# A change to a kernel

A Trainium2 kernel in raw Bass. Each change is traced through the code before it is run; then its result is given, and at the end why.

## The inputs

From the reference program:

~~~python
kernel_name = 'mk_adj_resnorm_d4_adj_r2_609c71'
~~~

The reference program's inputs, by name, type and shape:

~~~text
x: float32 [4096, 64]
adj: float32 [4096, 4096]
L0_gnn_W: float32 [2, 128, 64]
L1_gnn_W: float32 [64, 64]
L1_gnn_b: float32 [64]
L2_gnn_weight: float32 [4, 64, 64]
L3_gnn_W: float32 [64, 64]
L3_gnn_att_self: float32 [8, 8]
L3_gnn_att_neigh: float32 [8, 8]
L3_gnn_bias: float32 [8, 8]
~~~

## The kernel

This version passes the check below. Parts that the changes do not touch are left out, as marked.

~~~python
from contextlib import ExitStack
import concourse.bass as bass
from concourse import mybir
F32 = mybir.dt.float32
U32 = mybir.dt.uint32
I32 = mybir.dt.int32
ALU = mybir.AluOpType
ACT = mybir.ActivationFunctionType
X = mybir.AxisListType.X
P = 128
QUAD = 32
N, F = 4096, 64
H, D = 8, 8
BLOCKS = N // P
PANELS = 8
PB = BLOCKS // PANELS
PANEL = N // PANELS
QUARTERS = 4
TILE = PB * PANEL
TILES = 4
TURN_BANKS, MORE_BANKS = 3, 4
RING = 10
SLOTS = RING + TILES
SEGMENTS = PANELS
CUTS = 3
WIDE = 8
LAST_NORMS = [range(0, 8), range(8, 16), range(16, 24), range(24, 32)]
EPS = 1e-5
NEG = -1e10
HOP1, HOP2, PULL, COLUMN, BELOW, CHEB1, CHEB2, CHEB3 = range(8)
# ... lines 31 to 43 stand in the diff
        return [i] + list(range(i))
    if stage == CHEB3:
        return list(range(i, PANELS))
    return [i] + list(range(PANELS - 1, i, -1))
def is_fused(stage, i, k):
    return k < i if stage in (HOP1, CHEB2) else stage == CHEB1 and k > i
AGAIN = {0: (2, 3), 1: (2, 3), 2: (3,), 3: (3,)}
def is_early(i, k):
    return k // 2 not in AGAIN.get(i, ())
def is_again(i, k):
    return not is_early(i, k)
def is_turned(stage, i, k):
    return stage == HOP1 or stage == HOP2 and is_again(i, k)
def is_kept(stage, i, k):
# ... lines 58 to 83 stand in the diff
    return [k for k in (2 * c, 2 * c + 1) if k >= first]
def sequence():
    seq = squares(HOP1)
    for p, square in enumerate(HOP2_LIST):
# ... lines 88 to 96 stand in the diff
PULL_LIST = [s for s in SEQUENCE if s[0] in (PULL, COLUMN)]
PULL_NO = {s: n for n, s in enumerate(PULL_LIST)}
MULT_LIST = [s for s in SEQUENCE if s not in PULL_NO]
MULT_NO = {s: n for n, s in enumerate(MULT_LIST)}
TURN_LIST = [s for s in MULT_LIST if s[0] in (HOP1, HOP2) and is_turned(*s)]
TURN_NO = {s: n for n, s in enumerate(TURN_LIST)}
SCAN_NO = {s: n for n, s in enumerate(squares(HOP1))}
def last_scan(load):
    if len(load) == 4 and load[0] == HOP1:
        return max(SCAN_NO[HOP1, load[1], k] for k in (2 * load[2], 2 * load[2] + 1))
    return SCAN_NO.get(load)
def is_paired(stage, i, k):
    return stage == HOP1 and (i > 0 or k > 3) or stage == HOP2 and is_again(i, k)
HELD_TO = 5
def is_swapped(k, r):
# ... lines 112 to 123 stand in the diff
        return [load for r in pair(i + 1, c)
                for load in (halves(COLUMN, r, i // 2) if is_swapped(i, r) else [(BELOW, i, r)])]
    return [item]
# ... lines 127 to 166 stand in the diff
        for _ in range(PB):
            use = len(of)
            bank = use % (MORE_BANKS if square[0] == HOP1 else TURN_BANKS)
            of.append(bank)
            free.append(last.get(bank, -1) + 1)
            last[bank] = use
    return of, free
TURN_BANK, TURN_FREE = turn_banks()
def saves():
    count, of = [0] * TILES, {}
    for square in TURN_LIST:
        count[tile_slot(square)] += is_kept(*square)
        of[square] = count[tile_slot(square)]
    return of
SAVES = saves()
# ... lines 182 to 188 stand in the diff
        if stage not in (PULL, COLUMN, BELOW):
            to = far if is_far(stage, i, c) else near
            if (stage, i) not in to:
                to.append((stage, i))
    return {key: n for n, key in enumerate(near)}, {key: n for n, key in enumerate(far)}
NEAR_NO, FAR_NO = sum_order()
SENT = [s for s in SEQUENCE if s[0] == PULL]
SENT_NO = {s: n for n, s in enumerate(SENT)}
BROUGHT = [s for s in SEQUENCE if s[0] == BELOW]
BROUGHT_NO = {s: n for n, s in enumerate(BROUGHT)}
FIRST_BELOWS = len(belows(6) + belows(5) + belows(4))
LAST_OF = {}
for _square in MULT_LIST:
    LAST_OF[_square if _square[0] == BELOW else _square[:2] + (is_far(*_square),)] = MULT_NO[_square]
SUMS = [(stage, i) for stage in (HOP1, HOP2, CHEB1, CHEB2, CHEB3) for i in ROW_ORDER[stage]]
SUM_NO = {key: n for n, key in enumerate(SUMS)}
SUM_ROWS = {HOP1: "hop1", HOP2: "hop2", CHEB1: "t1", CHEB2: "t2", CHEB3: "f3"}
SUMMED_NO = {key: n for n, key in enumerate(s for s in SUMS if s[0] != CHEB3 or s[1])}
def bank_order():
    rows, flips = [], []
    for i in ROW_ORDER[HOP1]:
        flips.append(("x0", i))
# ... lines 211 to 217 stand in the diff
            flips.append(("x1", i))
    rows.append(("hop2", ROW_ORDER[HOP2][-1]))
    rows += [("pulled", k) for k in Y2_ORDER]
    for i in ROW_ORDER[CHEB1]:
        if i < PANELS - 1:
            rows.append(("t1", i + 1))
        flips.append(("y2", i))
    rows.append(("t1", 0))
    rows += [("t2", i) for i in ROW_ORDER[CHEB2]]
# ... lines 227 to 230 left out
    return {key: n for n, key in enumerate(rows)}, {key: n for n, key in enumerate(flips)}
ROWS_NO, FLIP_NO = bank_order()
CUT_PANELS = [(CHEB1, i) for i in (4, 3, 2, 1, 0)] + [(CHEB2, i) for i in range(2, PANELS)]
CUTS_WITH = {key: range(n * CUTS, min(BLOCKS, (n + 1) * CUTS)) for n, key in enumerate(CUT_PANELS)}
FLIP_YS = [key for key in FLIP_NO if key[0] == "y3"]
FLIP_STAGE = {"x0": HOP1, "x1": HOP2, "y2": CHEB1}
# ... lines 237 to 246 left out
def build(nc, x, adj, w_hop, w_gcn, b_gcn, w_cheb, w_gat, att_self, att_neigh, b_gat, out):
    ctx = ExitStack()
    with ctx:
# ... lines 250 to 260 left out
        shared = sb("shared", [P, QUARTERS, PANEL])
        low = sb("low", [P, PANELS, PANEL])
        below = sb("below", [P, QUARTERS, PANEL])
# ... lines 264 to 312 left out
        pe_near = ps("pe_near", [P, PANEL])
        pe_far = ps("pe_far", [P, PANEL])
# ... lines 315 to 327 left out
        multiplied = sem("multiplied")
        pulled = sem("pulled")
        halved = sem("halved")
        near_taken = sem("near_taken")
        far_taken = sem("far_taken")
# ... lines 333 to 380 left out
        def bank_of(item):
            if item[0] == PULL:
                return (pe_far, pe_more)[SENT_NO[item] % 2]
            if item[0] == COLUMN:
                return pe_turn[item[1] % 2]
            n = BROUGHT_NO[item]
            return (pe_near, pe_turn[2], pe_far, pe_more)[n if n < FIRST_BELOWS else n % 2]
        def turn_bank(use):
            return (pe_turn + [pe_more])[TURN_BANK[use]]
        def swap_bank(b):
            return (pe_far, pe_more, pe_turn[1], pe_turn[0])[b]
# ... lines 392 to 399 left out
            return pairs[:, :, 0, 0:2, :]
        def side(i):
            return slice(F * (i % 2), F * (i % 2) + F)
        def slot_of(s):
            return arena[:, s * TILE:(s + 1) * TILE].rearrange("p (m n) -> p m n", m=PB)
        def lying(square, m):
# ... lines 406 to 414 stand in the diff
        def half_of(stage, i):
            return half_sums[:, SUM_NO[stage, i] % 2, :]
        def sum_side(stage, i):
            if stage == CHEB1:
                return side(i)
            return slice(0, F) if stage == HOP1 else slice(F, P)
        def flip_side(stage, i):
            return slice(F, P) if sum_side(stage, i).start == 0 else slice(0, F)
        def unnormed_of(i):
            return second_hop[:, :, :] if ROW_ORDER[CHEB3].index(i) % 2 else spare[:, 0, :, :]
        def feats_bank(i):
            if i == ROW_ORDER[CHEB3][-1]:
                return pe_turn[0][:, :].rearrange("p (b n) -> p b n", b=PB)
            return pe_rows
        def flip_y_of(key):
            return flipped_y[:, FLIP_YS.index(key) % 2, :]
        def await_sums(eng, stage, i):
            n = SUM_NO[stage, i]
            if n >= 2:
                before, j = SUMS[n - 2]
                eng.wait_ge(rows_filled, ROWS_NO[SUM_ROWS[before], j] + 1)
        def await_flips(eng, key):
            n = FLIP_YS.index(key)
# ... lines 438 to 456 left out
        def _(sp):
            def await_slot(square):
                gone = AFTER[square]
                if gone is None:
                    return
                if gone[0] == "tile":
                    sp.wait_ge(multiplied, MULT_NO[gone[1]] + 1)
                    sp.wait_ge(stored[tile_slot(gone[1])], 16 * SAVES[gone[1]])
                    return
                user = LOAD_LAST[gone][1]
# ... lines 467 to 470 left out
                else:
                    sp.wait_ge(multiplied, MULT_NO[user] + 1)
                if last_scan(gone) is not None:
                    sp.wait_ge(scanned, last_scan(gone) + 1)
            def load(square):
                await_slot(square)
                if len(square) == 4:
                    _, i, c, half = square
                    rows, two = i * PANEL + half * (PANEL // 2), 2 * PANEL
                    sp.dma_start(arena[:, SLOT[square] * TILE:(SLOT[square] + 1) * TILE].rearrange("p (m n) -> p m n", m=PB // 2),
                                 adj[rows:rows + PANEL // 2, c * two:(c + 1) * two].rearrange("(m p) j -> p m j", p=P))\
                        .then_inc(loaded[SLOT[square]], 16)
                    return
                stage, i, k = square
                if stage == HOP1:
                    source = adj[i * PANEL:(i + 1) * PANEL, k * PANEL:(k + 1) * PANEL]
                else:
                    r, c = (k, i) if stage == BELOW else (i, k)
                    by = kept_by(r, c)
                    sp.wait_ge(stored[tile_slot(by)], 16 * SAVES[by])
                    sp.dma_start(slot_of(SLOT[square]).rearrange("p m n -> p (m n)"), turned_dram[r, c])\
                        .then_inc(loaded[SLOT[square]], 16)
                    return
                sp.dma_start(slot_of(SLOT[square]), source.rearrange("(m p) j -> p m j", p=P))\
                    .then_inc(loaded[SLOT[square]], 16)
            load(LOAD_LIST[0])
            for n, square in enumerate(LOAD_LIST[1:]):
                load(square)
                if n < PANELS:
                    sp.dma_start(rows_of(x0, n), rows_of(x_rows, n)).then_inc(x_loaded[n], 16)
            for n, i in enumerate(ROW_ORDER[CHEB3]):
# ... lines 502 to 527 left out
        def _(pool):
            for source, w, k in wb_loads:
                for half in range(2):
                    pool.dma_start(wb[F * half:F * half + F, w:w + k, F * half:F * half + F], source)\
# ... lines 532 to 534 left out
            for i, count in enumerate((heads_read, probs_ready, probs_turned, probs_copied)):
                pool.memset(lead[:, 2, i:i + 1], 0.0).then_inc(count, 1)
# ... lines 537 to 558 left out
        def _(pe):
            seen = set()
            passed = {"rows": 0, "flips": 0}
            def have(square):
                if square not in seen:
                    seen.add(square)
                    pe.wait_ge(loaded[SLOT[square]], 16 * LOADS[square])
            def turn(place):
# ... lines 567 to 570 left out
                for load in loads_of(square):
                    have(load)
                for b in range(PB):
                    use = PB * n + b
                    need(pe, evacuated, TURN_FREE[use])
                    for m in range(PB):
                        ins = pe.transpose(turn_bank(use)[:, m * P:(m + 1) * P],
                                           lying(square, m)[:, b * P:(b + 1) * P], ident[:, :])
# ... lines 579 to 585 stand in the diff
                stage, i, k = square
                both, far = is_fused(*square), is_far(*square)
                mates = [c for c in columns(stage, i) if is_far(stage, i, c) == far]
                first, last = k == mates[0], k == mates[-1]
                bank = pe_far if far else pe_near
                if first and far:
                    need(pe, far_taken, FAR_NO[stage, i])
                elif first:
                    need(pe, near_taken, NEAR_NO[stage, i])
                for b in range(PB):
# ... lines 596 to 598 left out
                    if both:
                        ins = pe.matmul(bank[:, :], vectors[:, k * PB + b, slot:slot + 2, :].rearrange("p a f -> p (a f)"),
                                        tile, start=(first and b == 0), stop=(last and b == PB - 1))
                    else:
                        ins = pe.matmul(bank[side(b), :], vectors[:, k * PB + b, slot, :], tile,
                                        start=(first and b < 2), stop=(last and b >= 2))
                ins.then_inc(multiplied, 1)
            def multiply_below(item):
                _, k, c = item
                held = pair(k + 1, c)
                n, bank = BROUGHT_NO[item], bank_of(item)
                if n == 0:
                    pe.wait_ge(near_taken, NEAR_NO[CHEB1, PANELS - 1])
# ... lines 612 to 614 left out
                for b in range(PB):
                    for r in held:
                        if is_swapped(k, r):
                            tile = lying((COLUMN, r, k), b)
                            pe.wait_ge(swapped_back, PB * SWAPS.index((k, r)) + b + 1)
                        else:
                            have((BELOW, k, r))
                            tile = slot_of(SLOT[BELOW, k, r])[:, b, :]
                        lone = len(held) == 1
                        ins = pe.matmul(bank[side(b if lone else r), :], vectors[:, k * PB + b, 0, :], tile,
                                        start=(b <= lone), stop=(b >= PB - 1 - lone))
                ins.then_inc(multiplied, 1)
# ... lines 627 to 629 left out
            def pull_row(i):
                pe.wait_ge(z_ready, ROW_ORDER[HOP2].index(i) + 1)
                for item in pulls(i):
                    n, bank = SENT_NO[item], bank_of(item)
                    if n == 0:
                        pe.wait_ge(far_taken, FAR_NO[CHEB1, PANELS - 2])
                        pe.wait_ge(evacuated, PB * PANELS * PANELS)
                    need(pe, sent_taken, n - 1)
                    for load in loads_of(item):
                        have(load)
                    for m in range(PB):
# ... lines 641 to 653 stand in the diff
                    for load in loads_of(item):
                        have(load)
# ... lines 656 to 662 stand in the diff
                passed["rows"] += 1
                need(pe, rows_taken, ROWS_NO[key])
            def next_flip(key):
                assert FLIP_NO[key] == passed["flips"], key
                passed["flips"] += 1
                need(pe, flip_taken, FLIP_NO[key])
            def flip(key, source, i):
                next_flip(key)
# ... lines 671 to 681 left out
            def hop1_rows(i):
# ... lines 683 to 686 left out
                pe.wait_ge(summed, SUMMED_NO[HOP1, i] + 1)
                project(F, [(sums_of(HOP1, i), stack[:, S_H1, :])])
            for i in ROW_ORDER[HOP1]:
                for at, k in enumerate(columns(HOP1, i)):
                    turn(MULT_NO[HOP1, i, k] + 1)
# ... lines 692 to 695 left out
                    multiply((HOP1, i, k), 0)
                    if at == 0:
                        flip(("x0", i), x0, i)
                    if at == 1 and i:
                        hop1_rows(i - 1)
            def hop2_rows(i):
                next_rows(("hop2", i))
                pe.wait_ge(flip_taken, FLIP_NO["x1", i] + 1)
                pe.wait_ge(summed, SUMMED_NO[HOP2, i] + 1)
                project(F, [(sums_of(HOP2, i), stack[:, S_H2, :])])
            for p, (_, i, k) in enumerate(HOP2_LIST):
                turn(MULT_NO[HOP2, i, k] + 1)
# ... lines 708 to 714 stand in the diff
                if k == columns(HOP2, i)[0]:
# ... lines 716 to 724 stand in the diff
                if k >= PANELS - 2:
                    pe.wait_ge(sent_taken, len(SENT))
                    project(F, [(pulled_acc[:, k // 2, :], weights)])
                else:
                    pe.wait_ge(pull_joined, QUARTERS - 1 - k // 2)
                    project(F, [(pulled_sums[:, k // 2, :], weights)])
            def below_rows(k, swaps=()):
                pe.wait_ge(y2_ready, Y2_ORDER.index(k) + 1)
                for at, item in enumerate(belows(k)):
                    multiply_below(item)
                    for n in swaps[at:at + 1]:
                        swap(n)
            def swap(n):
                k, r = SWAPS[n]
                for b in range(PB):
                    if n:
                        pe.wait_ge(swapped_back, PB * (n - 1) + b + 1)
                    elif b < 2:
                        pe.wait_ge(brought_taken, FIRST_BELOWS)
                    else:
                        pe.wait_ge(column_taken, QUARTERS - 1)
                    for m in range(PB):
                        ins = pe.transpose(swap_bank(b)[:, m * P:(m + 1) * P],
# ... lines 748 to 764 stand in the diff
            below_rows(4)
            swap(0)
            pulled_rows(1)
            below_rows(3, (1, 2))
            pulled_rows(0)
            below_rows(2, (3, 4, 5))
# ... lines 771 to 773 left out
            def t1_rows(i):
                next_rows(("t1", i))
                pe.wait_ge(flip_taken, FLIP_NO["y2", i] + 1)
                pe.wait_ge(summed, SUMMED_NO[CHEB1, i] + 1)
                project(P, [(sums_of(CHEB1, i), stack_wide[:, S_ODD if i % 2 else S_EVEN, :])])
            pe.wait_ge(brought_taken, len(BROUGHT))
            for i in ROW_ORDER[CHEB1]:
                for at, k in enumerate(columns(CHEB1, i)):
                    if k == i + 1:
                        pe.wait_ge(t1_ready, PANELS - k)
                    multiply((CHEB1, i, k), 0)
                    if at == 0:
# ... lines 786 to 796 left out
            for i in ROW_ORDER[CHEB2]:
                for at, k in enumerate(columns(CHEB2, i)):
# ... lines 799 to 801 left out
                    if at == 0 and i:
                        t2_rows(i - 1)
            def filter3(i):
                next_rows(("f3", i))
                if i:
                    pe.wait_ge(summed, SUMMED_NO[CHEB3, i] + 1)
                if is_far(CHEB3, i, i):
                    pe.wait_ge(far_taken, FAR_NO[CHEB3, i] + 1)
                else:
                    pe.wait_ge(near_taken, NEAR_NO[CHEB3, i] + 1)
                project(F, [(sums_of(CHEB3, i), stack[:, S_C3, :])])
# ... lines 813 to 819 left out
            def feats_of(i):
                if i == ROW_ORDER[CHEB3][-1]:
# ... lines 822 to 831 left out
            for p in CHEB3_STEPS:
                if p < len(CHEB3_LIST):
# ... lines 834 to 836 left out
                    multiply((CHEB3, i, k), 2)
# ... lines 838 to 847 left out
            with pe.If(one == 0):
# ... lines 849 to 853 left out
                for g in range(2):
                    with pe.Fori(0, BLOCKS) as b:
                        pe.wait_ge(heads_read, b + (g * BLOCKS + 1))
                        for h in range(4):
                            first = 4 * BLOCKS * g + h
                            pe.wait_ge(probs_ready, b * 4 + (first + 2))
                            for c in range(9):
                                if c < 8:
                                    if c >= 2:
                                        pe.wait_ge(probs_copied, b * 32 + (8 * first + c))
                                    else:
                                        pe.wait_ge(probs_copied, b * 32 + (8 * first + 1))
# ... lines 866 to 869 left out
                                if c >= 1:
                                    pe.wait_ge(probs_copied, b * 32 + (8 * first + c + 1))
                                    for t in range(4):
                                        j = 4 * (c - 1) + t
                                        head = (4 * g + h) * D
                                        ins = pe.matmul(pe_near[:, h * D:(h + 1) * D],
# ... lines 876 to 881 left out
        def _(act):
            act.wait_ge(consts_ready, P // QUAD)
            act.activation(neg_max[:, 0:1], ident[:, 0:1], ACT.Copy)
            def save(n):
                square = TURN_LIST[n]
                if is_kept(*square):
                    _, i, k = square
                    act.wait_ge(evacuated, PB * n + PB)
                    act.dma_start(turned_dram[i, k], tile_of(square).rearrange("p b n -> p (b n)"))\
                        .then_inc(stored[tile_slot(square)], 16)
            def evacuate(place):
                square = MULT_LIST[place]
                if square not in TURN_NO:
                    return
                n = TURN_NO[square]
                if n >= TILES:
# ... lines 898 to 903 stand in the diff
                    total = deg_part[:, square[1], square[2] * PB + b:square[2] * PB + b + 1]
                    act.activation(tile_of(square)[:, b, :], turn_bank(use)[:, :], ACT.Copy,
                                   accum_out=total if square[0] == HOP1 else None).then_inc(evacuated, 1)
                    if b == 1 and n:
                        save(n - 1)
            def take_near(stage, i):
                act.wait_ge(multiplied, LAST_OF[stage, i, False] + 1)
                await_sums(act, stage, i)
                act.activation(sums_of(stage, i), pe_near[:, :], ACT.Copy).then_inc(near_taken, 1)
            def take_third(i):
                far = is_far(CHEB3, i, i)
                half = slice(0, F) if i else slice(0, P)
                act.wait_ge(multiplied, LAST_OF[CHEB3, i, far] + 1)
                await_sums(act, CHEB3, i)
# ... lines 918 to 929 stand in the diff
                act.wait_ge(multiplied, LAST_OF[stage, i, False] + 1)
                await_sums(act, stage, i)
                act.activation(sums_of(stage, i)[half, :], pe_near[half, :], ACT.Copy).then_inc(halved, 1)
            def take_flip(name, i):
                stage = FLIP_STAGE[name]
                half = flip_side(stage, i)
                act.wait_ge(flip_filled, FLIP_NO[name, i] + 1)
                await_sums(act, stage, i)
                act.activation(sums_of(stage, i)[half, :], pe_flip[0:F, :], ACT.Copy).then_inc(flip_taken, 1)
            def take_rows(key, to, function):
                act.wait_ge(rows_filled, ROWS_NO[key] + 1)
                act.activation(to, pe_rows[:, :, 0:F], function).then_inc(rows_taken, 1)
            evacuate(0)
            for i in ROW_ORDER[HOP1]:
                for at, k in enumerate(columns(HOP1, i)):
                    evacuate(MULT_NO[HOP1, i, k] + 1)
                    if at == 0:
                        take_flip("x0", i)
                    if k == [c for c in columns(HOP1, i) if c >= i][-1]:
                        take_halves(HOP1, i)
                    if at == 1 and i:
                        take_rows(("hop1", i - 1), rows_of(x1, i - 1), ACT.Tanh)
                if i:
                    act.wait_ge(multiplied, LAST_OF[HOP1, i, True] + 1)
                    act.activation(low[:, i, :], pe_far[:, :], ACT.Copy).then_inc(far_taken, 1)
            def tanh_hop2(i):
                need(act, hop_taken, ROW_ORDER[HOP2].index(i))
# ... lines 957 to 963 stand in the diff
                if k == columns(HOP2, i)[0]:
                    take_flip("x1", i)
                if p == HOP2_END[i]:
                    take_halves(HOP2, i)
                if MULT_LIST[MULT_NO[HOP2, i, k]] == TURN_LIST[-1]:
                    save(len(TURN_LIST) - 1)
            tanh_hop2(ROW_ORDER[HOP2][-1])
            def take_column(c):
                act.wait_ge(pulled, PULL_NO[column_pulls(c)[-1]] + 1)
                act.activation(pulled_sums[:, c, :], pe_turn[c % 2][:, :], ACT.Copy).then_inc(column_taken, 1)
            for c in (2, 1, 0):
                take_column(c)
            for n, (k, r) in enumerate(SWAPS):
                act.wait_ge(swapped, PB * (n + 1))
                for b in range(PB):
                    act.activation(lying((COLUMN, r, k), b), swap_bank(b)[:, :], ACT.Copy).then_inc(swapped_back, 1)
            for i in ROW_ORDER[CHEB1]:
                take_side(CHEB1, i)
                take_flip("y2", i)
            act.wait_ge(centered, 1)
            act.activation(gat_w[:, :, :].rearrange("p h w -> p (h w)"), pe_turn[0][:, 0:2 * (F + 2 * H)], ACT.Copy)\
                .then_inc(center_taken, 1)
            for i in ROW_ORDER[CHEB2]:
                take_near(CHEB2, i)
            for p in CHEB3_STEPS:
                for j in cheb3_due(p, 0):
                    take_third(j)
                for j in cheb3_due(p, Y3_AFTER):
                    key = ("y3", j)
                    act.wait_ge(flip_filled, FLIP_NO[key] + 1)
                    await_flips(act, key)
                    act.activation(flip_y_of(key), pe_flip[:, 0:PANEL // 2], ACT.Copy).then_inc(flip_taken, 1)
            act.wait_ge(verdict_ready, 1)
            one = act.value_load(onehot[0:1, 0:1], min_val=0, max_val=1)
            with act.If(one == 0):
                for g in range(2):
                    with act.Fori(0, BLOCKS) as b:
                        for h in range(4):
                            first = 4 * BLOCKS * g + h
                            act.wait_ge(scores_ready, b * 4 + first + 1)
                            act.wait_ge(probs_turned, b * 32 + (8 * first + 1))
                            act.activation(probs(), scores(), ACT.Exp, bias=neg_max[:, h:h + 1],
                                           accum_out=weight_sum[:, h:h + 1]).then_inc(probs_ready, 1)
                            for c in range(8):
                                act.wait_ge(probs_turned, b * 32 + (8 * first + c + 2))
                                act.activation(low[:, c % TILES, :], pe_turn[c % 2][:, :], ACT.Copy)\
# ... lines 1010 to 1012 left out
        def _(dve):
            links = {"before": 0, "here": 0}
# ... lines 1015 to 1019 left out
            def join():
                count = links["before"] + links["here"]
                if loop:
                    var, start, per = loop[0]
                    count = var * per + (count - start * per)
                dve.wait_ge(vec, count)
# ... lines 1026 to 1028 left out
            def enter(var, start, per):
                links["before"] += links["here"]
                links["here"] = 0
                loop.append((var, start, per))
            def leave(turns):
                per = loop.pop()[2]
                assert links["here"] == per, f"a turn of the loop has {links['here']} links, not {per}"
                links["before"] += per * turns
# ... lines 1037 to 1043 left out
            def wide(a, count):
                return a.unsqueeze(2).to_broadcast([P, count, F])
            def for_all(i, count):
                return per_row[:, i, :].unsqueeze(1).to_broadcast([P, count, F])
            def work_of(count, room=spare):
                return room[:, 0, 0:count, :]
            def norm(count, to, room=spare):
                work, square = work_of(count, room), room[:, 1, 0:count, :]
                total = rowsum[:, 0:count]
                link(dve.tensor_reduce(total, work, X, ALU.add))
                link(dve.scalar_tensor_tensor(work, wide(total, count), -1.0 / F, work, ALU.mult, ALU.add))
                link(dve.tensor_tensor(square, work, work, ALU.mult))
                link(dve.tensor_reduce(total, square, X, ALU.add))
                v = root_x[:, 0:count]
                link(dve.tensor_scalar(v, total, 1.0 / F, EPS, ALU.mult, ALU.add))
                inverse_root(root_y[:, 0:count], v, root_t[:, 0:count])
                scale = wide(root_y[:, 0:count], count)
# ... lines 1061 to 1063 left out
            def scan(square):
                _, i, k = square
                for load in loads_of(square):
                    dve.wait_ge(loaded[SLOT[load]], 16 * LOADS[load])
# ... lines 1068 to 1095 left out
            for half in range(2):
                dve.memset(wb[F * half:F * half + F, 0:10, F - F * half:2 * F - F * half], 0.0)\
                    .then_inc(weights_zeroed, 1)
            def stack_weights():
# ... lines 1100 to 1112 left out
                for h in range(2):
                    half = side(h)
                    weights = wb[half, W_GAT, half]
                    mark(dve.tensor_copy(gat_w[half, h, 0:F], weights))
                    for s in range(2):
                        mark(dve.tensor_tensor(spare[half, 0, s, :], weights, per_row[half, 1 + s, :], ALU.mult))
                join()
                for h in range(2):
                    half = side(h)
                    link(dve.tensor_reduce(gat_w[half, h, F:F + 2 * H].rearrange("p (s h) -> p s h", s=2),
                                           spare[half, 0, 0:2, :].rearrange("p s (h d) -> p s h d", h=H), X, ALU.add))
                link(dve.memset(center[:, :], 0.0))
                for h in range(2):
                    mark(dve.memset(center[side(h), side(h)], -1.0 / F))
                join()
                dve.tensor_tensor(center[:, :], center[:, :], ident[:, :], ALU.add).then_inc(stack_ready, 1)
            def add_halves(stage, i):
# ... lines 1130 to 1136 stand in the diff
                    dve.wait_ge(far_taken, FAR_NO[HOP1, i] + 1)
                    ins = dve.tensor_tensor(to, to, low[half, i, :], ALU.add)
                ins.then_inc(summed, 1)
            for square in squares(HOP1):
                scan(square)
                if SCAN_NO[square] == 0:
                    stack_weights()
                    dve.wait_ge(consts_zeroed, 3)
                if square[2] == columns(HOP1, square[1])[1] and square[1]:
                    add_halves(HOP1, square[1] - 1)
                    name_cuts(square[1] - 1)
            add_halves(HOP1, PANELS - 1)
            def find_degrees():
                dve.wait_ge(evacuated, PB * TURN_NO[squares(HOP1)[-1]] + PB)
# ... lines 1151 to 1156 left out
            def norm_hop2(i):
                n = ROW_ORDER[HOP2].index(i)
# ... lines 1159 to 1166 left out
            def add_pulled(i):
                for item in pulls(i):
# ... lines 1169 to 1173 left out
            for p in range(len(HOP2_LIST)):
                for i in hop2_due(p, "rows"):
                    if i not in EARLY_SUMS.values():
                        add_halves(HOP2, i)
                    if i in EARLY_SUMS:
                        add_halves(HOP2, EARLY_SUMS[i])
# ... lines 1180 to 1184 left out
            last = ROW_ORDER[HOP2][-1]
            add_halves(HOP2, last)
            for i in late_pulls():
                add_pulled(i)
            norm_hop2(last)
            add_pulled(last)
            def join_pulled(c):
                dve.wait_ge(column_taken, QUARTERS - 1 - c)
# ... lines 1193 to 1195 left out
            def norm_pulled(k):
                dve.wait_ge(rows_filled, ROWS_NO["pulled", k] + 1)
                need(dve, y2_ready, Y2_ORDER.index(k))
# ... lines 1199 to 1204 left out
            def add_below(k):
                for item in belows(k):
                    dve.wait_ge(multiplied, LAST_OF[item] + 1)
                    need(dve, brought_taken, BROUGHT_NO[item])
                    lone = len(pair(k + 1, item[2])) == 1
                    half = slice(F if lone else 0, P)
                    to = below[half, item[2], :]
                    if lone:
                        link(dve.tensor_tensor(to, bank_of(item)[0:F, :], to, ALU.add))
                    dve.tensor_tensor(to, bank_of(item)[half, :], to, ALU.add).then_inc(brought_taken, 1)
# ... lines 1215 to 1254 left out
            def add_side(i):
                half, other = sum_side(CHEB1, i), flip_side(CHEB1, i)
                to = sums_of(CHEB1, i)[half, :]
                dve.wait_ge(halved, SUM_NO[CHEB1, i] + 1)
                dve.tensor_tensor(to, pe_near[other, :], to, ALU.add).then_inc(near_taken, 1)
                dve.wait_ge(near_taken, NEAR_NO[CHEB1, i] + 1)
                if i:
                    ins = dve.tensor_tensor(to, to, below[half, i // 2, :], ALU.add)
# ... lines 1263 to 1266 left out
            def add_low(i):
                dve.wait_ge(near_taken, NEAR_NO[CHEB2, i] + 1)
                to = sums_of(CHEB2, i)[F:P, :]
                return dve.tensor_tensor(to, to, low[F:P, i, :], ALU.add)
            def add_far(stage, i):
                dve.wait_ge(near_taken, NEAR_NO[stage, i] + 1)
                dve.wait_ge(multiplied, LAST_OF[stage, i, True] + 1)
                to = sums_of(stage, i)[sum_side(stage, i) if stage == CHEB1 else slice(0, F), :]
                dve.tensor_tensor(to, pe_far[0:F, :], to, ALU.add).then_inc(summed, 1)
                dve.tensor_copy(low[F:P, i, :], pe_far[F:P, :]).then_inc(far_taken, 1)
            for i in ROW_ORDER[CHEB1]:
# ... lines 1278 to 1280 left out
                read_cuts(CHEB1, i)
                if i < PANELS - 1:
                    add_far(CHEB1, i)
# ... lines 1284 to 1291 left out
            for i in ROW_ORDER[CHEB2]:
# ... lines 1293 to 1301 left out
            def norm_filtered(i):
                n = ROW_ORDER[CHEB3].index(i)
                dve.wait_ge(rows_filled, ROWS_NO["f3", i] + 1)
                dve.wait_ge(rows_taken, ROWS_NO["t2", i] + 1)
                if n >= 2:
                    dve.wait_ge(flip_filled, FLIP_NO["y3", ROW_ORDER[CHEB3][n - 2]] + 1)
# ... lines 1308 to 1324 left out
            def sum_third(i):
                far = is_far(CHEB3, i, i)
                dve.wait_ge(multiplied, LAST_OF[CHEB3, i, far] + 1)
                await_sums(dve, CHEB3, i)
                dve.tensor_tensor(sums_of(CHEB3, i)[F:P, :], (pe_far if far else pe_near)[F:P, :], low[F:P, i, :], ALU.add)\
# ... lines 1330 to 1350 left out
            dve.wait_ge(rows_taken, ROWS_NO["feats", ROW_ORDER[CHEB3][-1]] + 1)
            scale_y3(ROW_ORDER[CHEB3][-1])
# ... lines 1353 to 1363 left out
            def last_norm(n):
# ... lines 1365 to 1367 left out
                rows, count = slice(blocks[0], blocks[-1] + 1), len(blocks)
                work = work_of(count, wide_spare)
                link(dve.tensor_tensor(work, attended[:, rows, :], for_all(3, count), ALU.add))
                link(dve.scalar_tensor_tensor(two_by_two(work), two_by_two(work), 0.0, y3_of(rows), ALU.max, ALU.add))
                norm(count, normed_out[:, rows, :], wide_spare).then_inc(out_ready, 1)
            taken = links["before"] + links["here"]
# ... lines 1374 to 1378 left out
            with dve.Else():
# ... lines 1380 to 1383 left out
                for g in range(2):
                    dve.wait_ge(neigh_loaded, 64 * (g + 1))
                    with dve.Fori(0, BLOCKS) as b:
# ... lines 1387 to 1390 left out
                        for h in range(4):
                            head = 4 * g + h
                            first = 4 * BLOCKS * g + h
                            dve.wait_ge(probs_ready, b * 4 + (first + 1))
# ... lines 1395 to 1431 left out
~~~

## The check

Each version is built for the chip and then run in the instruction-level simulator with its race detector on. The run must end, and the outputs must be finite and agree with the reference within bounds. A version can fail by a data race, a semaphore race, a deadlock, NaN or inf, wrong values, a read of memory that it has not written, or a refusal by the build. The simulator fills memory that was never written with NaN and refuses most reads of bytes that still belong to an earlier tile.

## Change 1, to the kernel above

~~~diff
--- before.py
+++ after.py
@@ -31,13 +31,15 @@
 W_H1A, W_H1X, W_H2A, W_H2X, W_GCN, W_C0, W_C1, W_C2, W_C3, W_GAT = range(10)
 S_H1, S_H2, S_ONE, S_C3 = range(4)
 S_EVEN, S_ODD, S_C2 = range(3)
-ROW_ORDER = {HOP1: range(PANELS), HOP2: (0, 7, 1, 6, 2, 5, 3, 4), CHEB1: range(PANELS - 1, -1, -1),
+ROW_ORDER = {HOP1: range(PANELS), HOP2: (7, 4, 0, 5, 1, 6, 2, 3), CHEB1: range(PANELS - 1, -1, -1),
              CHEB2: range(PANELS), CHEB3: (1, 7, 0, 6, 5, 2, 4, 3)}
 def columns(stage, i):
     if stage == HOP1:
         if i % 2 == 0:
             return list(range(i, PANELS)) + list(range(i))
         return list(range(i + 1, PANELS)) + list(range(i - 1)) + [i, i - 1]
+    if stage == HOP2 and i == 4:
+        return list(range(i, PANELS))
     if stage == HOP2:
         return sorted(range(PANELS - 1, i - 1, -1), key=lambda k: is_again(i, k))
     if stage == CHEB2:
@@ -58,26 +60,27 @@
     return k < i or is_early(i, k) if stage == HOP1 else not is_early(i, k)
 def squares(stage):
     return [(stage, i, k) for i in ROW_ORDER[stage] for k in columns(stage, i)]
-HOP2_LIST = squares(HOP2)
+HOP2_LIST = squares(HOP2)[1:PANELS - 4] + squares(HOP2)[:1] + squares(HOP2)[PANELS - 4:]
+LAST_ROWS_AT = 1
 HOP2_END = {i: max(p for p, s in enumerate(HOP2_LIST) if s[1] == i) for i in range(PANELS)}
 ROWS_AFTER = 2
-PULL_AFTER = {0: 7, 7: 7, 1: 6, 6: 7, 2: 6, 5: 7, 3: 6}
+PULL_AFTER = {7: 4, 4: 7, 0: 7, 5: 7, 1: 6, 6: 7, 2: 7}
 CHEB3_LIST = squares(CHEB3)
 CHEB3_END = {i: max(p for p, s in enumerate(CHEB3_LIST) if s[1] == i) for i in range(PANELS)}
 Y3_AFTER, FEATS_AFTER = 5, 6
 def hop2_due(p, what):
     after = {i: ROWS_AFTER for i in PULL_AFTER} if what == "rows" else PULL_AFTER
     return [i for i in ROW_ORDER[HOP2][:-1] if HOP2_END[i] + after[i] == p]
-EARLY_SUMS = {0: 7, 1: 6}
+EARLY_SUMS = {7: 4, 1: 6}
 def late_pulls():
     return [i for i in ROW_ORDER[HOP2][:-1] if HOP2_END[i] + PULL_AFTER[i] >= len(HOP2_LIST)]
 def cheb3_due(p, after):
     return [i for i in ROW_ORDER[CHEB3] if CHEB3_END[i] + after == p]
 CHEB3_STEPS = range(len(CHEB3_LIST) + FEATS_AFTER)
 def pulls(i):
-    return [(PULL, i, c) for c in range(QUARTERS - 1, i // 2 - 1, -1)]
+    return [(PULL, i, c) for c in range(QUARTERS - 1, (i // 2 if i < PANELS - 1 else 0) - 1, -1)]
 def column_pulls(c):
-    return [(COLUMN, c, r) for r in range(PANELS - 1, 2 * c + 1, -1)]
+    return [(COLUMN, c, r) for r in range(PANELS - 2, 2 * c + 1, -1)]
 def belows(k):
     return [(BELOW, k, c) for c in range((k + 1) // 2, QUARTERS)]
 def pair(first, c):
@@ -88,9 +91,10 @@
         seq.append(square)
         for i in hop2_due(p, "pull"):
             seq += pulls(i)
+    seq += column_pulls(2)
     for i in late_pulls():
         seq += pulls(i)
-    seq += column_pulls(2) + column_pulls(1)[:-1] + pulls(ROW_ORDER[HOP2][-1]) + column_pulls(1)[-1:]
+    seq += column_pulls(1) + pulls(ROW_ORDER[HOP2][-1])
     seq += column_pulls(0) + belows(6) + belows(5) + belows(4) + belows(3) + belows(2) + belows(1) + belows(0)
     return seq + squares(CHEB1) + squares(CHEB2) + CHEB3_LIST
 SEQUENCE = sequence()
@@ -112,12 +116,15 @@
     return k < 2 and 1 < r < HELD_TO
 SWAPS = [(k, r) for k in (1, 0) for r in range(2, HELD_TO)]
 Y2_ORDER = (6, 5, 4, 3, 2, 1, 0, 7)
+SAME = (PANELS - 1, PANELS - 1)
 def loads_of(item):
     stage, i, c = item
     if is_paired(*item):
         return halves(HOP1 if stage == HOP1 else PULL, i, c // 2)
     if stage == PULL:
-        return halves(PULL, i, c)
+        return halves(HOP1 if i == PANELS - 1 else PULL, i, c)
+    if item == (HOP2,) + SAME:
+        return []
     if stage == COLUMN:
         return halves(COLUMN, c, i)
     if stage == BELOW:
@@ -127,40 +134,57 @@
 def halves(stage, i, c):
     return [(stage, i, c, half) for half in range(2)]
 def load_times():
-    first, last, before = {}, {}, -1
+    first, last, turn_at, before = {}, {}, {}, -1
     for place, item in enumerate(SEQUENCE):
         at = place
         if item in TURN_NO:
-            at = before - 0.5
+            at = turn_at[item] = before - 0.5
         if item not in PULL_NO:
             before = place
         for square in loads_of(item):
             first.setdefault(square, at)
             if square not in last or last[square][0] < at:
                 last[square] = at, item
-    return first, last
-LOAD_FIRST, LOAD_LAST = load_times()
+    return first, last, turn_at
+LOAD_FIRST, LOAD_LAST, TURN_AT = load_times()
 LOAD_LIST = sorted(LOAD_FIRST, key=lambda s: LOAD_FIRST[s])
 def tile_slot(square):
     return TURN_NO[square] % TILES
 def places():
-    slot, count, after = {}, {}, {}
+    slot, count, after, held = {}, {}, {}, {}
     holder = [None] * SLOTS
     loads = [0] * SLOTS
     gone = [-2] * RING + [None] * TILES
+    between, next_turn = {}, {}
     for square in TURN_LIST:
-        holder[RING + tile_slot(square)] = ("tile", square)
-        gone[RING + tile_slot(square)] = SEQUENCE.index(square)
+        t = tile_slot(square)
+        holder[RING + t] = ("tile", square)
+        gone[RING + t] = SEQUENCE.index(square)
+        if square[0] == HOP1:
+            between[t] = gone[RING + t], ("tile", square)
+        else:
+            next_turn.setdefault(t, square)
+    t = tile_slot((HOP1,) + SAME)
+    held[next_turn[t]] = (HOP2,) + SAME
+    del between[t]
     for square in LOAD_LIST:
         slots = range(SLOTS if square[0] >= COLUMN else RING)
         s = min(slots, key=lambda s: gone[s])
+        if square[0] == HOP2:
+            t = min(between, key=lambda t: between[t][0])
+            if between[t][0] < gone[s] and LOAD_LAST[square][0] < TURN_AT[next_turn[t]]:
+                loads[RING + t] += 1
+                slot[square], count[square], after[square] = RING + t, loads[RING + t], between[t][1]
+                between[t] = LOAD_LAST[square][0], square
+                held[next_turn[t]] = square
+                continue
         assert gone[s] < LOAD_FIRST[square], square
         loads[s] += 1
         slot[square], count[square], after[square] = s, loads[s], holder[s]
         holder[s] = square
         gone[s] = LOAD_LAST[square][0]
-    return slot, count, after
-SLOT, LOADS, AFTER = places()
+    return slot, count, after, held
+SLOT, LOADS, AFTER, HELD = places()
 def turn_banks():
     of, free, last = [], [], {}
     for square in TURN_LIST:
@@ -182,7 +206,7 @@
 def kept_by(i, k):
     return (HOP1, i, k) if is_kept(HOP1, i, k) else (HOP2, i, k)
 def is_far(stage, i, k):
-    return is_fused(stage, i, k) or stage == CHEB3 and ROW_ORDER[CHEB3].index(i) % 2 == 1
+    return is_fused(stage, i, k) or stage == HOP2 and i == 4 or stage == CHEB3 and ROW_ORDER[CHEB3].index(i) % 2 == 1
 def sum_order():
     near, far = [], []
     for stage, i, c in SEQUENCE:
@@ -211,7 +235,7 @@
         if i:
             rows.append(("hop1", i - 1))
     for p, (_, i, k) in enumerate(HOP2_LIST):
-        if p == 0:
+        if p == LAST_ROWS_AT:
             rows.append(("hop1", PANELS - 1))
         rows += [("hop2", i) for i in hop2_due(p, "rows")]
         if k == columns(HOP2, i)[0]:
@@ -406,9 +430,13 @@
             stage, i, k = square
             if (stage, i, k) in SLOT:
                 return slot_of(SLOT[square])[:, m, :]
+            if stage == PULL and i == PANELS - 1:
+                stage = HOP1
             start = SLOT[PULL if stage == HOP2 else stage, i, k // 2, m // 2] * TILE + (2 * (m % 2) + k % 2) * PANEL
             return arena[:, start:start + PANEL]
         def tile_of(square):
+            if square == (HOP2,) + SAME:
+                square = (HOP1,) + SAME
             return slot_of(RING + tile_slot(square) if square in TURN_NO else SLOT[square])
         def sums_of(stage, i):
             return sums[:, SUM_NO[stage, i] % 2, :]
@@ -579,7 +607,8 @@
                     ins.then_inc(turned, 1)
             def await_tile(square, b):
                 if square not in TURN_NO:
-                    have(square)
+                    for load in loads_of(square):
+                        have(load)
                 else:
                     pe.wait_ge(evacuated, PB * TURN_NO[square] + b + 1)
             def multiply(square, slot):
@@ -641,13 +670,13 @@
                         for k in pair(0, item[2]):
                             ins = pe.matmul(bank[side(k), :], z[:, i * PB + m, :], lying((PULL, i, k), m),
                                             start=(m == 0), stop=(m == PB - 1))
-                        if m == 0 and item == pulls(i)[-1]:
+                        if m == 0 and item[2] == i // 2:
                             own_rows(i, bank)
                     ins.then_inc(pulled, 1)
             def pull_column(items):
                 for item in items:
                     _, c, r = item
-                    if r == PANELS - 1:
+                    if r == PANELS - 2:
                         pe.wait_ge(evacuated, PB * len(TURN_LIST))
                         if c == 0:
                             pe.wait_ge(column_taken, 1)
@@ -656,7 +685,7 @@
                     for m in range(PB):
                         for k in pair(0, c):
                             ins = pe.matmul(bank_of(item)[side(k), :], z[:, r * PB + m, :], lying((COLUMN, r, k), m),
-                                            start=(r == PANELS - 1 and m == 0), stop=(r == 2 * c + 2 and m == PB - 1))
+                                            start=(r == PANELS - 2 and m == 0), stop=(r == 2 * c + 2 and m == PB - 1))
                     ins.then_inc(pulled, 1)
             def next_rows(key):
                 assert ROWS_NO[key] == passed["rows"], key
@@ -708,7 +737,7 @@
                 if k == PANELS - 1 and i == ROW_ORDER[HOP2][0]:
                     pe.wait_ge(rows_taken, ROWS_NO["hop1", PANELS - 1] + 1)
                 multiply((HOP2, i, k), 1)
-                if p == 0:
+                if p == LAST_ROWS_AT:
                     hop1_rows(PANELS - 1)
                 for j in hop2_due(p, "rows"):
                     hop2_rows(j)
@@ -716,9 +745,6 @@
                     flip(("x1", i), x1, i)
                 for j in hop2_due(p, "pull"):
                     pull_row(j)
-            for j in late_pulls():
-                pull_row(j)
-            hop2_rows(ROW_ORDER[HOP2][-1])
             def pulled_rows(k):
                 next_rows(("pulled", k))
                 weights = wb[:, W_GCN, F * (k % 2):F * (k % 2) + F]
@@ -748,17 +774,20 @@
                                            lying((COLUMN, r, k), m)[:, b * P:(b + 1) * P], ident[:, :])
                     ins.then_inc(swapped, 1)
             pull_column(column_pulls(2))
-            pull_column(column_pulls(1)[:-1])
+            hop2_rows(ROW_ORDER[HOP2][-1])
+            for j in late_pulls():
+                pull_row(j)
+            pull_column(column_pulls(1))
             pull_row(ROW_ORDER[HOP2][-1])
-            pull_column(column_pulls(1)[-1:])
+            pull_column(column_pulls(0)[:1])
             pulled_rows(6)
-            pull_column(column_pulls(0)[:1])
+            pull_column(column_pulls(0)[1:2])
             pulled_rows(5)
-            pull_column(column_pulls(0)[1:3])
+            pull_column(column_pulls(0)[2:3])
             pulled_rows(4)
-            pull_column(column_pulls(0)[3:5])
+            pull_column(column_pulls(0)[3:4])
             pulled_rows(3)
-            pull_column(column_pulls(0)[5:])
+            pull_column(column_pulls(0)[4:])
             below_rows(6)
             below_rows(5)
             pulled_rows(2)
@@ -898,6 +927,8 @@
                     before = TURN_LIST[n - TILES]
                     act.wait_ge(multiplied, MULT_NO[before] + 1)
                     need(act, stored[tile_slot(square)], 16 * SAVES[before])
+                    if square in HELD:
+                        act.wait_ge(multiplied, MULT_NO[HELD[square]] + 1)
                 for b in range(PB):
                     use = PB * n + b
                     act.wait_ge(turned, use + 1)
@@ -918,12 +949,16 @@
                 act.activation(sums_of(CHEB3, i)[half, :], (pe_far if far else pe_near)[half, :], ACT.Copy)\
                     .then_inc(far_taken if far else near_taken, 1)
             def take_halves(stage, i):
-                half = sum_side(stage, i)
-                act.wait_ge(multiplied, LAST_OF[stage, i, False] + 1)
+                half, far = sum_side(stage, i), is_far(stage, i, i)
+                act.wait_ge(multiplied, LAST_OF[stage, i, far] + 1)
                 await_sums(act, stage, i)
                 other = flip_side(stage, i)
-                act.activation(half_of(stage, i), pe_near[:, :], ACT.Copy).then_inc(near_taken, 1)
-                act.wait_ge(near_taken, NEAR_NO[stage, i] + 1)
+                if far:
+                    act.activation(half_of(stage, i), pe_far[:, :], ACT.Copy).then_inc(far_taken, 1)
+                    act.wait_ge(far_taken, FAR_NO[stage, i] + 1)
+                else:
+                    act.activation(half_of(stage, i), pe_near[:, :], ACT.Copy).then_inc(near_taken, 1)
+                    act.wait_ge(near_taken, NEAR_NO[stage, i] + 1)
                 act.activation(sums_of(stage, i)[half, :], half_of(stage, i)[other, :], ACT.Copy).then_inc(halved, 1)
             def take_side(stage, i):
                 half = sum_side(stage, i)
@@ -957,7 +992,7 @@
                 take_rows(("hop2", i), second_hop[:, :, :], ACT.Tanh)
             for p, (_, i, k) in enumerate(HOP2_LIST):
                 evacuate(MULT_NO[HOP2, i, k] + 1)
-                if p == 0:
+                if p == LAST_ROWS_AT:
                     take_rows(("hop1", PANELS - 1), rows_of(x1, PANELS - 1), ACT.Tanh)
                 for j in hop2_due(p, "rows"):
                     tanh_hop2(j)
@@ -1130,7 +1165,10 @@
                 half = sum_side(stage, i)
                 to = sums_of(stage, i)[half, :]
                 dve.wait_ge(halved, SUM_NO[stage, i] + 1)
-                dve.wait_ge(near_taken, NEAR_NO[stage, i] + 1)
+                if is_far(stage, i, i):
+                    dve.wait_ge(far_taken, FAR_NO[stage, i] + 1)
+                else:
+                    dve.wait_ge(near_taken, NEAR_NO[stage, i] + 1)
                 ins = dve.tensor_tensor(to, to, half_of(stage, i)[half, :], ALU.add)
                 if i:
                     link(ins)
~~~

### Trace

1. Hunks in order.
 - `ROW_ORDER[HOP2]` becomes (7,4,0,5,1,6,2,3). Row 4 gets columns 4..7. `HOP2_LIST` is rotated, with new `LAST_ROWS_AT`, `PULL_AFTER` and `EARLY_SUMS`. `pulls(7)` covers c=3..0, and `column_pulls` starts at r=6.
 - `sequence()`: `column_pulls(2)` moves before the late pulls.
 - `loads_of`: PULL row 7 reuses the HOP1 halves, and (HOP2,7,7) loads nothing.
 - `load_times` and `places`: HOP2 loads may borrow arena slots RING+t between the last HOP1 tile and the next HOP2 turned tile; `HELD` records them.
 - `is_far`: HOP2 row 4 accumulates in `pe_far`.
 - `bank_order`, `lying`, `tile_of`, `await_tile`, `pull_row`, `pull_column` and the PE and ACT `LAST_ROWS_AT` lines follow suit.
 - PE tail order is changed. ACT `evacuate` gains a `HELD` wait. `take_halves` and `add_halves` gain a far branch.

2. The HOP2 order by hand. `squares(HOP2)` begins (7,7),(4,4),(4,5),(4,6),(4,7). The slices `[1:4] + [:1] + [4:]` give p0 (4,4), p1 (4,5), p2 (4,6), p3 (7,7), p4 (4,7). Row 0 sorts its not-again columns first: p5 (0,3), p6 (0,2), p7 (0,1), p8 (0,0), p9 (0,7), p10 (0,6), p11 (0,5), p12 (0,4). Row 5 is p13-15, row 1 p16-22, row 6 p23-24, row 2 p25-30, row 3 p31-35, 36 in all.

3. Is `x1` panel 7 ready for p3 and p4? `hop1_rows(7)` runs after the p1 multiply, and at p3 `if k == PANELS - 1 and i == ROW_ORDER[HOP2][0]` (i=7, k=7) waits for `rows_taken`. p4 comes after on the same engine. Panel 6 at p2 is covered by `next_rows` inside `hop1_rows(7)`, which needs hop1 row 6 taken.

4. Could ACT and PE lock at p0? ACT's `take_flip("x1", 4)` has sum number 9, so `await_sums` waits for the rows of (HOP1,7), filled by PE at p1. PE reaches p1 without a turn: `AGAIN` has no key 4, so row 4 is unturned, and p1 needs only its load. `hop1_rows(7)` needs hop1 row 6 taken, which ACT did during HOP1 row 7. No cycle there.

5. (HOP2,7,7) reads the tile of (HOP1,7,7). HOP1 row 7 runs columns 0,1,2,3,4,5,7,6, so turn numbers 60..63 are (7,4),(7,5),(7,7),(7,6) in tile slots t=0,1,2,3. HOP2 turned tiles start at number 64: (0,7) t0, (0,6) t1, (0,5) t2, (0,4) t3. `held[(0,5)]` is (HOP2,7,7), and `act.wait_ge(multiplied, MULT_NO[HELD[square]] + 1)` guards the overwrite. PE itself waited on `evacuated` for that tile in HOP1, so the reuse holds.

6. The borrowed slots. Sequence places: HOP1 is 0..63, p0..p7 are 64..71, `pulls(7)` are 72..75 (due at `HOP2_END[7]` 3 + 4 = 7), p8 is 76, p9 is 77. The initial `between` is {t0: 60 (7,4), t1: 61 (7,5), t3: 63 (7,6)}; t2 is deleted.

7. The ring at that point. All eight HOP1 row 7 halves are now last read by `pulls(7)`, so their `gone` is 72..75. The other two ring slots hold the halves of row 6, c=2, last used by turning (6,5) at 54-0.5 = 53.5. Allocation of HOP2 loads:
 - (4,4): ring 53.5 beats 60, so ring; that slot's `gone` becomes 64.
 - (4,5): ring; `gone` becomes 65.
 - (4,6): ring minimum 64, `between` minimum t0=60, and 66 < `TURN_AT[(0,7)]` = 75.5, so slot t0, after tile (7,4).
 - (4,7): t1=61 < 64, and 68 < 76.5, so slot t1, after tile (7,5).
 - (0,3): `between` is {t0: 66, t1: 68, t3: 63}; 63 < 64, and 69 < `TURN_AT[(0,4)]` = 78.5, so slot t3, with `AFTER` = ("tile", (HOP1,7,6)).

8. When do those tiles release? `await_slot` has `sp.wait_ge(stored[tile_slot(gone[1])], 16 * SAVES[gone[1]])`, so the tile's save must have landed. Saves are issued late: in `evacuate`, `if b == 1 and n: save(n - 1)`. Tile (7,4), n=60, is saved while n=61 is evacuated; (7,5) while n=62 is. Both happen within HOP1, so t0 and t1 are served.

9. Tile (7,6) is n=63. Its save needs `evacuate` of n=64, which is (0,7) at p9. Is (7,6) saved at all, so that the wait counts it? `is_kept` for HOP1 is `k < i or is_early(i, k)`: 6 < 7 is true, so `SAVES` includes it, and it is the last HOP1 save in slot t3. Could another line save it? The only other call is `save(len(TURN_LIST) - 1)`, for the last HOP2 tile. The ACT lines between HOP1 and the HOP2 loop contain none.

10. The cycle. SP blocks on the load of (0,3) until (7,6) is stored. ACT stores (7,6) inside `evacuate(MULT_NO[HOP2, i, k] + 1)` at p8, after `turned` reaches PE's second transpose of (0,7). PE turns (0,7) only at p8 by `turn(MULT_NO[HOP2, i, k] + 1)`. PE at p5 must first multiply (0,3): `await_tile` calls `have((HOP2,0,3))`, which waits on `loaded[13]`. That load never issues. ACT also stops at p5, in `take_flip("x1", 0)`, whose flip PE issues after that multiply. None of the three can advance.

11. Could (0,3) avoid being a load? `is_paired` needs `is_again(0,3)`: 3//2 = 1 is not in (2,3), so it is unpaired; it is not `SAME`, and `loads_of` ends in `[item]`. The load stands, and SP issues loads in list order with no way past it.

12. Remaining places, briefly. The far branch of row 4: `take_halves` copies `pe_far` and `add_halves` waits on `far_taken`, a consistent pair. `column_pulls` from r=6: the start flag is moved to `r == PANELS - 2` too, and `pulls(7)` supplies c=0..2 for row 7. The DVE's summing of pulled items is partly left out and is not judged.

13. Weighing. The cycle of step 10 follows from static slot assignment and fixed queue orders, so it does not depend on timing, and it is reached at p5 before any output. The forecast is a deadlock: SP waits on `stored` of (HOP1,7,6), ACT on PE, and PE on SP's load of (HOP2,0,3).

Verdict before the run: it deadlocks (chance of passing: 5 in 100).

### Result

The version deadlocked.

~~~text
DeadlockException: Deadlock detected!
simulate(): machine quiescent with 34 timeline(s) still parked — deadlock:
  core 0 I-250: parked on SemWait { wait: SyncWait { sync_type: semaphore, id: 117, ant_name: Some("stored3"), wait_mode: sem_ge_imm, wait_value: Some(208), wait_reg: None }, receive_overhead_ns: 0 }
  core 0 I-3058: parked on SemWait { wait: SyncWait { sync_type: semaphore, id: 113, ant_name: Some("loaded13"), wait_mode: sem_ge_imm, wait_value: Some(16), wait_reg: None }, receive_overhead_ns: 29 }
  core 0 I-6858: parked on SemWait { wait: SyncWait { sync_type: semaphore, id: 144, ant_name: Some("rows_filled"), wait_mode: sem_ge_imm, wait_value: Some(9), wait_reg: None }, receive_overhead_ns: 8 }
  core 0 I-8412: parked on SemWait { wait: SyncWait { sync_type: semaphore, id: 145, ant_name: Some("rows_taken"), wait_mode: sem_ge_imm, wait_value: Some(9), wait_reg: None }, receive_overhead_ns: 7 }
[cut]
~~~

## Trying a fix

Step 10 found this cycle: `stored3` at 208 is the 13th save of that tile slot, `(HOP1, 7, 6)`, and `loaded13` at 16 is the borrowed load of `(HOP2, 0, 3)`. ACT's `rows_filled` 9 is `("hop2", 7)`, due at p5. A repair must issue save 63 before the HOP2 steps, keeping the borrowed slot.

~~~diff
--- before.py
+++ after.py
@@ -936,5 +936,5 @@
                     act.activation(tile_of(square)[:, b, :], turn_bank(use)[:, :], ACT.Copy,
                                    accum_out=total if square[0] == HOP1 else None).then_inc(evacuated, 1)
-                    if b == 1 and n:
+                    if b == 1 and n and TURN_LIST[n - 1] != squares(HOP1)[-1]:
                         save(n - 1)
             def take_near(stage, i):
@@ -991,4 +991,5 @@
                 need(act, hop_taken, ROW_ORDER[HOP2].index(i))
                 take_rows(("hop2", i), second_hop[:, :, :], ACT.Tanh)
+            save(TURN_NO[squares(HOP1)[-1]])
             for p, (_, i, k) in enumerate(HOP2_LIST):
                 evacuate(MULT_NO[HOP2, i, k] + 1)
~~~

ACT has evacuated number 63 before it enters the HOP2 loop, so its save there waits on nothing later. SP can then fill slot 13 before p5. The guard in `evacuate` stops a second save, so `SAVES` still counts right. Slot assignment is unchanged, and `HELD` protects the loaded square until its multiply. The remaining risk is a fault that the deadlock hid, in the reordered pulls or in left-out lines that sum them; the printed orders show no further cycle. Chance of passing: 82 in 100.

The patched version passed the check.

The run confirms that no wait is left unmet in the simulator; the patched version was not run on a chip. It cures the fault: the same save is issued once, earlier, and every borrowed slot stays. "A repair must issue save 63 before the HOP2 steps" is too strict: on ACT, any point before `tanh_hop2(7)` at p5 would do. `places()` could also withhold the slot, losing that borrowing.

## Why change 1 failed

The rule comes from the code: a wait must not depend on an increment that is queued behind work needing what the wait holds back. Before the change, `range(SLOTS if square[0] >= COLUMN else RING)` kept HOP2 loads out of tile slots, so the late save was harmless. A chip would hang as well (not run): the Trainium skill's DMA page puts a DMA's semaphore wait on the issuing sequencer.

The trace in hindsight. The forecast was right. Steps 7 to 10 decided it. A recount gives thirteen kept tiles in slot 3 up to and including (7,6), and agrees with the 53.5, 75.5, 76.5 and 78.5 there.

Step 10 is false in "ACT also stops at p5, in `take_flip("x1", 0)`": `hop2_due(5, "rows")` holds row 7 (3 + 2 = 5), so `tanh_hop2(7)` comes first. That wait still depends on PE's p5 multiply, so the ring stands.

The result bears out step 9's answer that no other line saves the tile in time. Step 12 leaves DVE's omitted lines unjudged; the patched version's pass shows no fault there in the simulator.

To carry over. When a change lets a load reuse a buffer that a deferred store must first empty, find the instruction that issues that last store and check that it does not sit behind work needing the load.
